# A change to a kernel

A Trainium2 kernel in raw Bass. Each change is traced through the code before it is run; then its result is given, and at the end why.

## The inputs

From the reference program:

~~~python
kernel_name = 'mk_flamingo_gated_d2_seqx_r8_f6c735'
~~~

The reference program's inputs, by name, type and shape:

~~~text
x: float32 [32, 64, 256]
ctx_512: float32 [32, 64, 64]
g_xattn: float32 [2]
g_ffn: float32 [2]
L0_xattn_q_norm_w: float32 [256]
L0_xattn_k_norm_w: float32 [64]
L0_xattn_w_out: float32 [256, 256]
L0_ffn_router_scale: float32 [256]
L0_ffn_gate_w: float32 [256, 8]
L0_ffn_gate_up: float32 [8, 256, 512]
L0_ffn_down: float32 [8, 256, 256]
L0_ffn_per_expert_scale: float32 [8]
L1_xattn_Wq: float32 [2048, 256]
L1_xattn_w_kc_q: float32 [16, 128, 192]
L1_xattn_w_kc_kv: float32 [16, 128, 64]
L1_xattn_W_qr: float32 [16, 192, 64]
L1_xattn_W_kr: float32 [16, 64, 64]
L1_xattn_Wo: float32 [256, 2048]
L1_ffn_gate_w: float32 [256, 768]
L1_ffn_up_w: float32 [256, 768]
L1_ffn_down_w: float32 [768, 256]
L1_ffn_gate_scale: float32 [768]
L1_ffn_up_scale: float32 [768]
L1_ffn_down_scale: float32 [256]
~~~

## The kernel

This version passes the check below. Parts that the changes do not touch are left out, as marked.

~~~python
import concourse.bass as bass
from concourse import mybir
from contextlib import ExitStack
FP32 = mybir.dt.float32
F32R = mybir.dt.float32r
BF16 = mybir.dt.bfloat16
I32 = mybir.dt.int32
U32 = mybir.dt.uint32
ALU = mybir.AluOpType
ACT = mybir.ActivationFunctionType
AX = mybir.AxisListType
B, S, C, DCTX = 32, 64, 256, 64
P = 128
NT = B * S // P
NBLK, TPB = NT // 4, 4
BT = TPB * P
CT = C // P
H, HD, KVH = 16, 16, 4
NE, ED = 8, 256
KD, DCQ, R = 128, 192, 64
# ... lines 21 to 30 left out
class Link:
    def __init__(self, eng, sem, base=0):
        self.eng, self.sem, self.base, self.n = eng, sem, base, 0
    def __call__(self, ins):
        ins.then_inc(self.sem, 1)
        self.n += 1
        self.eng.wait_ge(self.sem, self.base + self.n)
def rsqrt(nc, link, y, v, tmp):
    link(nc.vector.tensor_scalar(tmp.bitcast(I32), v.bitcast(I32), 1, None, ALU.logical_shift_right))
    estimate = 0x5F3759DF - (3 << 23) - (1 << 31)
    link(nc.vector.tensor_scalar(y.bitcast(I32), tmp.bitcast(I32), -1.0, float(estimate), ALU.mult, ALU.add))
    for i in range(3):
        link(nc.vector.scalar_tensor_tensor(tmp, v, 4.0 ** (3 - i), y, ALU.mult, ALU.mult))
        link(nc.vector.tensor_tensor(tmp, tmp, y, ALU.mult))
        link(nc.vector.scalar_tensor_tensor(y, tmp, -3.0, y, ALU.add, ALU.mult))
def split_passes(hi, lo):
    return ((hi[0], hi[1]), (lo[0], hi[1]), (hi[0], lo[1]))
def ln_rstd(nc, g, link, second_eps=None):
    bn, mean, var, d = g["bn"], g["mean"][:], g["var"][:], g["ta"][:, 0]
    link(nc.vector.tensor_tensor(d, bn[:, :, 1], bn[:, :, 4], ALU.subtract))
    link(nc.vector.tensor_tensor(var, bn[:, :, 2], bn[:, :, 5], ALU.add))
    nc.vector.tensor_tensor(mean, bn[:, :, 1], bn[:, :, 4], ALU.add)
# ... lines 53 to 55 left out
    link(nc.vector.scalar_tensor_tensor(var, d, 0.25, var, ALU.mult, ALU.add))
    v = g["ta"]
    if second_eps is None:
        link(nc.vector.tensor_scalar(v[:, 0], var, LN_EPS, None, ALU.add))
        rsqrt(nc, link, g["r"][:, 0], v[:, 0], g["tb"][:, 0])
    else:
        nc.vector.tensor_scalar(v[:, 0], var, LN_EPS, None, ALU.add)
        link(nc.vector.tensor_scalar(v[:, 1], var, 1.0 + second_eps, LN_EPS * second_eps, ALU.mult, ALU.add))
        rsqrt(nc, link, g["r"][:], v[:], g["tb"][:])
        link(nc.vector.tensor_tensor(v[:, 0], v[:, 0], g["r"][:, 0], ALU.mult))
        link(nc.vector.tensor_tensor(g["r2"][:], v[:, 0], g["r"][:, 1], ALU.mult))
def stack_kernel(nc, a, out):
    top = ExitStack()
    def scope(stack, phase=""):
        def sb(name, shape, dt=FP32):
            return stack.enter_context(nc.sbuf_tensor(phase + name, shape, dt))
        def pb(name, shape, dt=FP32):
            return stack.enter_context(nc.psum_tensor(phase + name, shape, dt))
        def sem(name):
            return stack.enter_context(nc.semaphore(phase + name))
        return sb, pb, sem
    with top:
        sb, _, _ = scope(top)
        g = {
            "x": sb("x_res", [P, NT, C]),
            "const": sb("const", [P, C_MASK]),
            "kvr": sb("kv_roped_dup", [P, B, DCTX]),
            "mhi": sb("m_hi", [P, CT, H * DCTX], F32R),
# ... lines 84 to 91 stand in the diff
            "dsg": sb("ffn_down_scale", [P, C]),
            "bn": sb("bn_stats", [P, NT, 6]),
            "mean": sb("mean", [P, NT]),
            "var": sb("variance", [P, NT]),
            "r": sb("rstd", [P, 2, NT]),
            "r2": sb("second_rstd", [P, NT]),
            "ta": sb("small_a", [P, 2, NT]),
            "tb": sb("small_b", [P, 2, NT]),
        }
        with ExitStack() as es:
            sbm, _, _ = scope(es)
            g["whi"] = sbm("moe_hi", [P, NE, 1536], F32R)
            g["wlo"] = sbm("moe_lo", [P, NE, 1536], F32R)
            with ExitStack() as es0:
# ... lines 106 to 108 left out
                g["kr"] = sb0("k_roped", [P, NT, DCTX])
# ... lines 110 to 124 left out
def setup_phase(nc, a, g, sb, pb, sem):
    ident = g["const"][:, C_ID:C_ID + P]
    ctx = sb("ctx_tok", [P, NT, DCTX])
    kn = sb("k_normed", [P, NT, DCTX])
    rk = sb("k_rstd", [P, NT])
    ms = sb("k_mean_sq", [P, NT])
    tmp = sb("newton", [P, NT])
    kt1 = sb("k_cos", [P, NT, DCTX])
    kt2 = sb("k_sin", [P, NT, DCTX])
# ... lines 134 to 140 left out
    gw = sb("router_w", [P, CT, NE])
    rsc = sb("router_scale", [P, CT])
    mask = sb("mask", [P, 512])
    ps_w = pb("ps_woutT", [P, 512])
# ... lines 145 to 148 left out
    with nc.Block() as block:
# ... lines 150 to 158 left out
        def _(act):
# ... lines 160 to 170 left out
            act.dma_start(gw[:], a["L0_ffn_gate_w"].rearrange("(t p) e -> p t e", p=P)).then_inc(s_small, 16)
# ... lines 172 to 180 left out
            act.activation(g["woutT"][:], ps_w[:], ACT.Copy)
# ... lines 182 to 184 left out
        def _(pe):
            pe.wait_ge(s_const, 16)
            pe.wait_ge(s_wo, 4 * 16)
            for g2 in range(2):
                for ot in range(2):
                    last = nc.tensor.transpose(ps_w[:, (2 * g2 + ot) * P:(2 * g2 + ot + 1) * P],
                                               wout[:, ot, g2 * P:(g2 + 1) * P], ident)
            last.then_inc(s_wt, 1)
        @block.vector
        def _(dve):
            link = Link(dve, s_v)
            dve.wait_ge(s_ctx, 16)
            link(nc.vector.tensor_tensor(kn[:], ctx[:], ctx[:], ALU.mult))
            link(nc.vector.tensor_reduce(ms[:], kn[:], AX.X, ALU.add))
            link(nc.vector.tensor_scalar(ms[:], ms[:], 1.0 / DCTX, RMS_EPS, ALU.mult, ALU.add))
# ... lines 200 to 203 left out
            for w, nh, cw, sw in ((qw, H, g["cqw"], g["sqw"]), (kw, KVH, ckw, skw)):
# ... lines 205 to 209 left out
            nc.vector.tensor_tensor(kt1[:], kn[:], bc(ckw[:], 1, NT), ALU.mult)
            k4, s4 = (v.rearrange("p t (h d) -> p t h d", d=HD) for v in (kn[:], kt2[:]))
            w4 = bc(skw[:].rearrange("p (h d) -> p h d", d=HD), 1, NT)
            nc.vector.tensor_tensor(s4[:, :, :, 0:8], k4[:, :, :, 8:16], w4[:, :, :, 0:8], ALU.mult)
            link(nc.vector.tensor_tensor(s4[:, :, :, 8:16], k4[:, :, :, 0:8], w4[:, :, :, 8:16], ALU.mult))
            link(nc.vector.tensor_tensor(g["kr"][:], kt1[:], kt2[:], ALU.add))
            nc.vector.tensor_copy(g["identb"][:], ident)
# ... lines 217 to 222 left out
            dve.wait_ge(s_small, 8 * 16)
            link(last)
            for t in range(CT):
                nc.vector.tensor_scalar(gw[:, t], gw[:, t], rsc[:, t:t + 1], float(C) ** -0.5,
# ... lines 227 to 234 stand in the diff
            ln_rstd(nc, g, link, RMS_EPS)
        @block.gpsimd
        def _(pool):
            link = Link(pool, s_g)
# ... lines 239 to 242 left out
            link(nc.gpsimd.tensor_tensor(g["kvr"][:, :, 0:32], g["ctxdup"][:, :, 32:64], bc(sin1[:, 0:32], 1, B), ALU.mult))
            link(nc.gpsimd.tensor_tensor(g["kvr"][:, :, 32:64], g["ctxdup"][:, :, 0:32], bc(sin1[:, 32:64], 1, B), ALU.mult))
            link(nc.gpsimd.tensor_tensor(g["kvr"][:], kv1[:], g["kvr"][:], ALU.add))
def attn0_phase(nc, a, g, sb, pb, sem):
    ident = g["const"][:, C_ID:C_ID + P]
    VW = HD + 1
    HH = H // 2
# ... lines 250 to 255 left out
    kbd = sb("k_blockdiag", [P, 4, 4, S])
    pr_ = sb("probs", [P, H, S])
    pT = sb("probsT", [P, H // 2, P])
    vbd = sb("v_blockdiag", [P, 2, KVH, 2 * VW])
    on = sb("heads_out", [P, H, HD])
    oT = sb("heads_outT", [P, 2, P])
    mx = sb("score_max", [P, H])
    rec = sb("sum_recip", [P, H])
    stage = sb("moe_stage", [P, 1536])
    ps_s = pb("ps_scores", [P, 2, 512])
    ps_pT = pb("ps_probsT", [P, H // 2, P])
    ps_qk = pb("ps_qkT", [P, 4, P])
    ps_o = pb("ps_heads", [P, 512])
    ps_oT = pb("ps_headsT", [P, 512])
    ps_y = pb("ps_y", [P, 512])
    pso = ps_o[:, 0:H * VW]
# ... lines 272 to 278 left out
    with nc.Block() as block:
        @block.sync
        def _(sp):
# ... lines 282 to 289 left out
            with sp.Fori(1, NE) as e:
# ... lines 291 to 293 left out
        def _(pool):
# ... lines 295 to 300 left out
            def repeat_k(t, first=False):
                if not first:
# ... lines 303 to 305 left out
            def values(t, first=False):
                if not first:
                    pool.wait_ge(s_pv, t)
                dst = vbd[:].rearrange("p b g (h w) -> p (b g) h w", w=VW)[:, :, :, 0:HD]
                src = g["ctxdup"][:, bass.ds(2 * t, 2), :].rearrange("p b (g d) -> p (b g) d", d=HD)
                nc.gpsimd.tensor_tensor(dst, bc(src, 2, 2), bc(bc(half, 1, 2 * KVH), 3, HD), ALU.mult).then_inc(s_vb, 1)
            def expert(e):
                pool.wait_ge(s_whi, e + 1)
                nc.gpsimd.tensor_tensor(g["wlo"][:, e, :], stage[:], g["whi"][:, e, :].bitcast(FP32),
                                        ALU.subtract).then_inc(s_wlo, 1)
            ones = vbd[:].rearrange("p b g (h w) -> p (b g) h w", w=VW)[:, :, :, HD]
            nc.gpsimd.tensor_copy(ones, bc(half, 1, 2 * KVH)).then_inc(s_v0, 1)
            repeat_k(0, first=True)
# ... lines 319 to 321 left out
            def step(t, first=False):
                repeat_k(t + 2)
                rotate(t + 2)
                values(t, first)
            step(0, first=True)
# ... lines 327 to 336 left out
        def _(dve):
            def rope_norm(t):
                nc.vector.tensor_scalar(qn[:], g["x"][:, t, :], g["mean"][:, bass.ds(t, 1)], g["r"][:, 1, bass.ds(t, 1)],
                                        ALU.subtract, ALU.mult).then_inc(s_qn, 1)
                dve.wait_ge(s_qn, t + 1)
                nc.vector.tensor_tensor(qc[:], qn[:], g["cqw"][:], ALU.mult).then_inc(s_qc, 1)
            def rope_sum(t, first=False):
                dve.wait_ge(s_qc, t + 1)
                dve.wait_ge(s_rot, 2 * (t + 1))
                if not first:
                    dve.wait_ge(s_qkT, t)
                nc.vector.tensor_tensor(qr[:], qc[:], qs[:], ALU.add).then_inc(s_qr, 1)
            def shift(t, j):
# ... lines 350 to 353 left out
                hs = slice(HH * j, HH * (j + 1))
                sv = ps_s[:, j].rearrange("p (h k) -> p h k", k=S)
                nc.vector.tensor_reduce(mx[:, hs], sv, AX.X, ALU.max).then_inc(s_mx, 1)
                dve.wait_ge(s_mx, n)
                nc.vector.tensor_tensor(pr_[:, hs], sv, bc(mx[:, hs], 2, S), ALU.subtract).then_inc(s_sh, 1)
# ... lines 359 to 364 left out
            def residual(t):
                dve.wait_ge(s_y, t + 1)
                nc.vector.scalar_tensor_tensor(g["x"][:, t, :], ps_y[:, 0:C], g["tg"][:, 0:1], g["x"][:, t, :],
                                               ALU.mult, ALU.add).then_inc(s_x, 1)
# ... lines 369 to 395 left out
        def _(act):
# ... lines 397 to 408 left out
            def probsT(t):
                act.wait_ge(s_pT, t + 1)
                nc.scalar.activation(pT[:], ps_pT[:], ACT.Copy).then_inc(s_pTe, 1)
            def headsT(t):
                act.wait_ge(s_oT, t + 1)
                nc.scalar.activation(oT[:], ps_oT[:, 0:2 * P], ACT.Copy).then_inc(s_oTe, 1)
            def expert(e):
                act.wait_ge(s_wl, 32 * (e + 1))
                nc.scalar.activation(g["whi"][:, e, :], stage[:], ACT.Copy).then_inc(s_whi, 1)
# ... lines 418 to 430 left out
            step(0, first=True)
# ... lines 432 to 439 left out
            step(15, scores=False, keys=False)
            headsT(15)
        @block.tensor
        def _(pe):
            def qkT(t):
# ... lines 445 to 447 left out
                for c in range(2):
                    nc.tensor.transpose(ps_qk[:, c], qr[:, c * P:(c + 1) * P], ident)
                for c in range(2):
                    last = nc.tensor.transpose(ps_qk[:, 2 + c], kr[:, c * P:(c + 1) * P], ident)
                last.then_inc(s_qkT, 1)
            def scores(t):
                pe.wait_ge(s_qkE, t + 1)
                for g2 in range(2):
                    nc.tensor.matmul(ps_s[:, g2], g["identb"][:], g["maskb"][:], start=True, stop=False,
                                     skip_group_check=True)
                    for b2 in range(2):
                        for ct in range(2):
                            o = ct * 256
                            last = nc.tensor.matmul(ps_s[64 * b2:64 * b2 + 64, g2, o:o + 256],
                                                    qT[64 * g2:64 * g2 + 64, ct, 64 * b2:64 * b2 + 64],
                                                    kbd[64 * g2:64 * g2 + 64, 2 * ct + b2],
                                                    start=False, stop=True, skip_group_check=True)
                    last.then_inc(s_sc, 1)
            def probsT(t):
                pe.wait_ge(s_pr, 2 * t + 2)
                for q in range(H // 2):
                    last = nc.tensor.transpose(ps_pT[:, q], pr_[:, 2 * q:2 * q + 2].rearrange("p h k -> p (h k)"), ident)
                last.then_inc(s_pT, 1)
            def heads(t):
                pe.wait_ge(s_pTe, t + 1)
                pe.wait_ge(s_vb, t + 1)
                for b2 in range(2):
                    for q in range(H // 2):
                        kvh = 2 * ((q // 2) % 2) + q // 4
                        last = nc.tensor.matmul(pso[64 * b2:64 * b2 + 64, q * 2 * VW:(q + 1) * 2 * VW],
                                                pT[:, q, 64 * b2:64 * b2 + 64], vbd[:, b2, kvh],
                                                start=True, stop=True)
                last.then_inc(s_pv, 1)
            def headsT(t):
                pe.wait_ge(s_on, t + 1)
                ov = on[:].rearrange("p (c h) d -> p c (h d)", c=2)
                for c in range(2):
                    last = nc.tensor.transpose(ps_oT[:, c * P:(c + 1) * P], ov[:, c], ident)
# ... lines 486 to 491 left out
            def step(t, first=False, next_scores=True, keys=True):
                probsT(t)
                if not first:
                    headsT(t - 1)
                if next_scores:
                    scores(t + 1)
                if not first:
# ... lines 499 to 504 left out
            scores(0)
            qkT(1)
            step(0, first=True)
            with pe.Fori(1, NT - 2) as t:
                step(t)
            step(NT - 2, keys=False)
            step(NT - 1, next_scores=False, keys=False)
            headsT(NT - 1)
            project(NT - 1)
def moe_phase(nc, a, g, sb, pb, sem):
    ident = g["const"][:, C_ID:C_ID + P]
    y = sb("y", [P, TPB, C])
    yhi = sb("yT_hi", [P, CT, BT], F32R)
    ylo = sb("yT_lo", [P, CT, BT], F32R)
    gl = sb("gelu", [P, 2, BT])
    ac = sb("act", [P, 2, BT])
    ahi = sb("act_hi", [P, 2, 2, BT], F32R)
    alo = sb("act_lo", [P, 2, 2, BT], F32R)
    lg = sb("logits", [P, TPB, NE])
    pb_ = sb("router_probs", [P, TPB, NE])
# ... lines 525 to 530 left out
    c0 = sb("comb0", [P, TPB, NE])
    c1 = sb("comb1", [P, TPB, NE])
    comb = sb("comb", [P, TPB, NE])
# ... lines 534 to 545 left out
    ps_g = [pb(f"ps_gate{f}", [P, BT]) for f in range(2)]
    ps_u = [pb(f"ps_up{f}", [P, BT]) for f in range(2)]
    ps_t = pb("ps_yT", [P, CT, BT])
    ps_d = pb("ps_down", [P, TPB, C])
    s_v = sem("dve_step")
    s_yn, s_yt, s_yh, s_yl = sem("y_normed"), sem("y_transposed"), sem("y_hi"), sem("y_lo")
    s_lg, s_rx, s_re = sem("logits_ready"), sem("router_shifted"), sem("router_exp")
    s_gu, s_gl, s_ac, s_ah, s_al = sem("gate_up_ready"), sem("gelu_ready"), sem("act_ready"), sem("act_hi"), sem("act_lo")
# ... lines 554 to 560 stand in the diff
        @block.sync
        def _(sp):
            def load(gr):
                hs = bass.ds(GH * gr, GH)
                hk = bass.ds(KD * GH * gr, KD * GH)
                sp.dma_start(wkcq[:], a["L1_xattn_w_kc_q"][hs].rearrange("h k q -> k h q")).then_inc(s_wl, 16)
                for t in range(2):
                    src = a["L1_xattn_W_qr"][hs, 96 * t:96 * t + 96, :].rearrange("h q r -> q h r")
                    sp.dma_start(wqr[:, t], src).then_inc(s_wl, 16)
                sp.dma_start(wkr[:], a["L1_xattn_W_kr"][hs].rearrange("h d r -> d h r")).then_inc(s_wl, 16)
                src = a["L1_xattn_Wq"].rearrange("(h k) c -> k h c", k=KD)[:, hs, :]
                sp.dma_start(wq[:], src).then_inc(s_wl, 16)
                sp.dma_start(wkv[:], a["L1_xattn_w_kc_kv"][hs].rearrange("h k d -> k h d")).then_inc(s_wl, 16)
                src = a["L1_xattn_Wo"].rearrange("(t o) n -> o t n", o=P)[:, :, hk]
                sp.dma_start(wo[:], src).then_inc(s_wl, 16)
# ... lines 576 to 580 left out
        def _(dve):
            def normed(k):
                for u in range(TPB):
                    t = TPB * k + u
                    nc.vector.tensor_scalar(y[:, u], g["x"][:, t, :], g["mean"][:, bass.ds(t, 1)], g["r"][:, 0, bass.ds(t, 1)],
                                            ALU.subtract, ALU.mult).then_inc(s_yn, 1)
            def low(k):
                dve.wait_ge(s_yh, k + 1)
                nc.vector.tensor_tensor(ylo[:], ps_t[:], yhi[:].bitcast(FP32), ALU.subtract).then_inc(s_yl, 1)
            def shift(k):
# ... lines 591 to 601 stand in the diff
                link(nc.vector.tensor_tensor(pb_[:], pb_[:], bc(m4[:], 2, NE), ALU.mult))
                dve.sem_inc(s_pw, 1)
                for u in range(TPB):
                    last = nc.vector.max(top8[:, u], pb_[:, u])
                link(last)
                link(nc.vector.tensor_tensor(s4[:], top8[:, :, 0], top8[:, :, 1], ALU.add))
# ... lines 608 to 613 left out
                link(nc.vector.reciprocal(m4[:], s4[:]))
                link(nc.vector.tensor_tensor(tw[:], top8[:, :, 0:2], bc(m4[:], 2, 2), ALU.mult))
                iota = bc(g["const"][:, C_IOTA:C_IOTA + NE], 1, TPB)
                for c, j in ((c0, 0), (c1, 1)):
# ... lines 618 to 624 stand in the diff
            def mix(k, e):
                for u in range(TPB):
                    t = TPB * k + u
                    if u % 2 == 0:
                        dve.wait_ge(s_dn, 2 * NE * k + (2 * e + u // 2 + 1))
                    if e:
                        dve.wait_ge(s_mix, TPB * NE * k + (TPB * (e - 1) + u + 1))
                    nc.vector.scalar_tensor_tensor(g["x"][:, t, :], ps_d[:, u], comb[:, u, e:e + 1], g["x"][:, t, :],
                                                   ALU.mult, ALU.add).then_inc(s_mix, 1)
            def statistics(k):
                for u in range(TPB):
                    t = TPB * k + u
                    dve.wait_ge(s_mix, TPB * NE * k + (TPB * (NE - 1) + u + 1))
                    nc.vector.bn_stats(g["bn"][:, t, :], g["x"][:, t, :])
            def products(k, e):
                n = MT * k + (e + 1)
                if e == 0:
                    dve.wait_ge(s_mt, n)
                    nc.vector.tensor_copy(kcqT, ps_t[0:96].rearrange("p t (h k) -> p t h k", h=GH)).then_inc(s_me, 1)
                elif e == 1:
                    dve.wait_ge(s_mt, n)
                    nc.vector.tensor_copy(a1T[:], ps_t[:, 0, 0:2 * KD].rearrange("p (h k) -> p h k", h=2)).then_inc(s_me, 1)
                elif e == 3:
                    dve.wait_ge(s_mt, n)
                    nc.vector.tensor_copy(a2[:], ps_t[:, :, 0:2 * DCTX].rearrange("p h (q d) -> p h q d", q=2)).then_inc(s_me, 1)
                elif e == 4:
                    dve.wait_ge(s_me, ME * k + 6)
                    nc.vector.tensor_tensor(g["mlo"][:, :, bass.ds(k * 256, 256)], ps_t[:, 0].rearrange("p (t n) -> p t n", t=CT),
                                            g["mhi"][:, :, bass.ds(k * 256, 256)].bitcast(FP32),
                                            ALU.subtract).then_inc(s_me, 1)
            def act_(k, e, f):
                m = 2 * NE * k + (2 * e + f + 1)
                if not isinstance(m, int):
                    m = dve.snap(m)
                dve.wait_ge(s_gl, m)
                nc.vector.tensor_tensor(ac[:, f], gl[:, f], ps_u[f][:], ALU.mult).then_inc(s_ac, 1)
                dve.wait_ge(s_ah, m)
                nc.vector.tensor_tensor(alo[:, e % 2, f], ac[:, f], ahi[:, e % 2, f].bitcast(FP32),
                                        ALU.subtract).then_inc(s_al, 1)
            def block_(k, last=False):
                for e in range(NE - 1):
                    act_(k, e + 1, 0)
                    act_(k, e + 1, 1)
                    if e == NE - 2 and not last:
# ... lines 669 to 673 left out
                if last:
                    mix(k, NE - 1)
                else:
                    shift(k + 1)
                    act_(k + 1, 0, 0)
                    router(k + 1)
                    act_(k + 1, 0, 1)
                    mix(k, NE - 1)
                statistics(k)
                if not last:
                    weights(k + 1)
# ... lines 685 to 694 stand in the diff
            block_(NBLK - 1, last=True)
        @block.scalar
        def _(act):
            def high(k):
                act.wait_ge(s_yt, k + 1)
                nc.scalar.activation(yhi[:], ps_t[:], ACT.Copy).then_inc(s_yh, 1)
            def router(k):
                act.wait_ge(s_rx, k + 1)
                nc.scalar.activation(pb_[:], lg[:], ACT.Exp).then_inc(s_re, 1)
            def products(k, e):
                n = MT * k + (e + 1)
                if e == 1:
                    act.wait_ge(s_mt, n)
                    nc.scalar.activation(krT[:], ps_t[:, 1, 0:2 * DCTX], ACT.Copy).then_inc(s_me, 1)
                elif e == 2:
                    act.wait_ge(s_mt, n)
                    nc.scalar.activation(woT, ps_t[:].rearrange("p t (h c) -> p (t h) c", h=2), ACT.Copy).then_inc(s_me, 1)
                elif e == 4:
                    act.wait_ge(s_mt, n)
                    nc.scalar.activation(g["pm"][:, bass.ds(k * 2, 2), :], ps_t[:, 1].rearrange("p (t n) -> p t n", t=2), ACT.Copy)
                    nc.scalar.activation(g["mhi"][:, :, bass.ds(k * 256, 256)], ps_t[:, 0].rearrange("p (t n) -> p t n", t=CT),
                                         ACT.Copy).then_inc(s_me, 1)
            def act_(k, e):
                for f in range(2):
                    m = 2 * NE * k + (2 * e + f + 1)
                    if not isinstance(m, int):
                        m = act.snap(m)
                    act.wait_ge(s_gu, m)
                    nc.scalar.activation(gl[:, f], ps_g[f][:], ACT.Gelu).then_inc(s_gl, 1)
                    act.wait_ge(s_ac, m)
                    nc.scalar.activation(ahi[:, e % 2, f], ac[:, f], ACT.Copy).then_inc(s_ah, 1)
            def block_(k, last=False):
                for e in range(NE - 1):
                    act_(k, e + 1)
                    products(k, e)
                if not last:
                    high(k + 1)
# ... lines 732 to 739 stand in the diff
        @block.tensor
        def _(pe):
            whi, wlo = g["whi"], g["wlo"]
            def yT(k):
                for u in range(TPB):
                    pe.wait_ge(s_yn, TPB * k + (u + 1))
                    for c in range(CT):
                        last = nc.tensor.transpose(ps_t[:, c, u * P:(u + 1) * P], y[:, u, c * P:(c + 1) * P], ident)
                last.then_inc(s_yt, 1)
# ... lines 749 to 759 stand in the diff
                    if not first:
                        pe.wait_ge(s_ac, 2 * NE * k + 2 * (e - 1) + (f + 1))
                    for ps, o in ((ps_g[f], f * P), (ps_u[f], ED + f * P)):
                        for j, (w, yy) in enumerate(split_passes((whi, yhi), (wlo, ylo))):
                            for c in range(CT):
                                last = nc.tensor.matmul(ps[:], w[:, e, c * 512 + o:c * 512 + o + P], yy[:, c],
                                                        start=(j + c == 0), stop=(j == 2 and c == 1))
                    last.then_inc(s_gu, 1)
            def down(k, e, first=False):
                pe.wait_ge(s_al, 2 * NE * k + 2 * (e + 1))
                for u in range(TPB):
                    if not first and u % 2 == 0:
                        pe.wait_ge(s_mix, TPB * NE * k + TPB * (e - 1) + (u + 2))
                    for j, (w, aa) in enumerate(split_passes((whi, ahi), (wlo, alo))):
# ... lines 774 to 776 left out
                                                    start=(j + f == 0), stop=(j == 2 and f == 1))
                    if u % 2:
                        last.then_inc(s_dn, 1)
            def products(k, e):
# ... lines 781 to 786 stand in the diff
                                                       wkcq[:, h, 96 * t:96 * t + 96], ident)
                elif e == 1:
                    pe.wait_ge(s_me, ME * k + 1)
                    for h, pr, h2 in heads:
                        for t in range(2):
                            nc.tensor.matmul(ps_t[64 * h2:64 * h2 + 64, 0, pr * KD:(pr + 1) * KD],
                                                    wqr[:, t, h], kcqT[:, t, h], start=(t == 0), stop=(t == 1))
                    for pr in range(2):
                        last = nc.tensor.transpose(ps_t[:, 1, pr * DCTX:(pr + 1) * DCTX],
                                                   wkr[:, 2 * pr:2 * pr + 2, :].rearrange("p h r -> p (h r)"),
                                                   ident[0:DCTX, 0:DCTX])
                elif e == 2:
                    pe.wait_ge(s_me, ME * k + 3)
                    for h in range(GH):
                        for ot in range(2):
                            o = (h % 2) * C + ot * P
                            last = nc.tensor.transpose(ps_t[:, h // 2, o:o + P], wo[:, ot, h * KD:(h + 1) * KD], ident)
                elif e == 3:
                    pe.wait_ge(s_me, ME * k + 4)
                    for h, pr, h2 in sorted(heads, key=lambda v: v[2]):
                        last = nc.tensor.matmul(ps_t[:, h2, pr * DCTX:(pr + 1) * DCTX], a1T[64 * h2:64 * h2 + 64, pr],
                                                krT[64 * h2:64 * h2 + 64, pr], start=True, stop=True)
                elif e == 4:
                    pe.wait_ge(s_me, ME * k + 5)
                    for h, pr, h2 in heads:
                        nc.tensor.matmul(ps_t[64 * h2:64 * h2 + 64, 1, pr * C:(pr + 1) * C], wkv[:, h], woT[:, h],
                                         start=True, stop=True)
                    for ct in range(CT):
                        for h, pr, h2 in heads:
                            o = (ct * GH + h) * DCTX
                            last = nc.tensor.matmul(ps_t[:, 0, o:o + DCTX], wq[:, h, ct * P:(ct + 1) * P], a2[:, h2, pr],
# ... lines 818 to 821 left out
            def block_(k, first=False, last=False):
                for e in range(NE):
                    if e + 1 < NE:
                        up(k, e + 1)
                        products(k, e)
                    elif not last:
                        logits(k + 1)
                        up(k + 1, 0)
                    if e == NE - 2 and not last:
                        pe.wait_ge(s_me, ME * (k + 1))
# ... lines 832 to 839 stand in the diff
            block_(NBLK - 1, last=True)
def attn1_phase(nc, a, g, sb, pb, sem):
    ident = g["const"][:, C_ID:C_ID + P]
    NP = H // 2
    HH = H // 2
# ... lines 845 to 853 stand in the diff
    mx = sb("score_max", [P, H])
    sm = sb("prob_sum", [P, H])
    rec = sb("sum_recip", [P, H])
    raw = sb("ffn_raw", [P, 3 * 1536])
    QN = 3 * 1536 // NBLK
    p2 = sb("power_of_two", [P, QN])
    rnd = sb("rounded", [P, QN])
    ps_s = pb("ps_scores", [P, 2, 512])
# ... lines 862 to 872 stand in the diff
                                   sem("ctx_in_sbuf"), sem("y_ready"))
    s_x, s_yf = sem("x_updated"), sem("y_bank_free")
    QSTEPS = 6
    with nc.Block() as block:
        @block.sync
        def _(sp):
            for j, (name, t) in enumerate((("L1_ffn_gate_w", 2), ("L1_ffn_up_w", 2), ("L1_ffn_down_w", 6))):
# ... lines 880 to 882 left out
        def _(pool):
            half = g["const"][:, C_HALF:C_HALF + 2]
            def keys(t, u, first=False):
                if not first:
                    pool.wait_ge(s_c, t - (TPB - 1))
# ... lines 888 to 893 stand in the diff
                for u in range(TPB):
                    keys(TPB * k + u, u)
        @block.vector
        def _(dve):
            def const_or_snap(n):
                return n if isinstance(n, int) else dve.snap(n)
            def normed(k):
                for u in range(TPB):
                    t = TPB * k + u
                    nc.vector.tensor_scalar(y[:, u], g["x"][:, t, :], g["mean"][:, bass.ds(t, 1)], g["r"][:, 0, bass.ds(t, 1)],
                                            ALU.subtract, ALU.mult).then_inc(s_yn, 1)
            def low(k):
                dve.wait_ge(s_yh, k + 1)
                nc.vector.tensor_tensor(ylo[:], ps_c[:], yhi[:].bitcast(FP32), ALU.subtract).then_inc(s_yl, 1)
            def ffn_weights(k):
                link = Link(dve, s_q8, k * QSTEPS)
# ... lines 910 to 912 left out
                link(nc.vector.tensor_tensor(rnd[:], w, p2[:], ALU.add))
                link(nc.vector.tensor_tensor(rnd[:], rnd[:], p2[:], ALU.subtract))
                link(nc.vector.tensor_scalar(p2[:], rnd[:], OVERFLOW, 0.0, ALU.mult, ALU.mult))
                link(nc.vector.tensor_tensor(g["wq8"][:, bass.ds(k * QN, QN)], rnd[:], p2[:], ALU.add))
                assert link.n == QSTEPS
            def shift(t, j):
                n = const_or_snap(2 * t + (j + 1))
                hs = slice(HH * j, HH * (j + 1))
                sv = ps_s[:, j].rearrange("p (h k) -> p h k", k=S)
# ... lines 922 to 924 left out
                nc.vector.tensor_tensor(z[:, hs], sv, bc(mx[:, hs], 2, S), ALU.subtract).then_inc(s_sh, 1)
            def normalise(t, j):
                n = const_or_snap(2 * t + (j + 1))
                hs = slice(HH * j, HH * (j + 1))
                dve.wait_ge(s_ex, n)
                nc.vector.tensor_reduce(sm[:, hs], z[:, hs], AX.X, ALU.add).then_inc(s_sum, 1)
# ... lines 931 to 933 left out
                nc.vector.tensor_tensor(z[:, hs], z[:, hs], bc(rec[:, hs], 2, S), ALU.mult).then_inc(s_pr, 1)
            def residual(t):
                n = const_or_snap(t + 1)
                dve.wait_ge(s_y, n)
                nc.vector.scalar_tensor_tensor(g["x"][:, t, :], ps_y[:, 0:C], g["tg"][:, 1:2], g["x"][:, t, :],
                                               ALU.mult, ALU.add).then_inc(s_x, 1)
# ... lines 940 to 951 left out
                            normalise(t + 1, j)
                    residual(t)
                    if u == 1 and not last:
                        normed(k + 1)
# ... lines 956 to 961 stand in the diff
            for j in range(2):
                shift(0, j)
                normalise(0, j)
            with dve.Fori(0, NBLK - 1) as k:
# ... lines 966 to 968 left out
        def _(act):
            def high(k):
                act.wait_ge(s_yt, k + 1)
                nc.scalar.activation(yhi[:], ps_c[:], ACT.Copy).then_inc(s_yh, 1)
# ... lines 973 to 982 stand in the diff
            def exps(t, j):
                act.wait_ge(s_sh, 2 * t + (j + 1))
                hs = slice(HH * j, HH * (j + 1))
                nc.scalar.activation(z[:, hs], z[:, hs], ACT.Exp).then_inc(s_ex, 1)
            def ctxT(t):
                act.wait_ge(s_c, t + 1)
                nc.scalar.activation(cT[:].rearrange("p q b s -> p b q s"), ps_c[:].rearrange("p b (q s) -> p b q s", q=NP),
                                     ACT.Copy).then_inc(s_ce, 1)
            def block_(k, last=False):
                for u in range(TPB):
# ... lines 993 to 995 left out
                    if u == 2 and not last:
                        high(k + 1)
                    if u == 3 and not last:
                        queries(k + 1)
# ... lines 1000 to 1015 stand in the diff
        @block.tensor
        def _(pe):
            def yT(k):
                for u in range(TPB):
                    pe.wait_ge(s_yn, TPB * k + (u + 1))
                    for c in range(CT):
                        last = nc.tensor.transpose(ps_c[:, c, u * P:(u + 1) * P], y[:, u, c * P:(c + 1) * P], ident)
                last.then_inc(s_yt, 1)
            def queries(k):
                for p in range(NP):
                    if p >= 2:
                        pe.wait_ge(s_qe, NP * k + (p - 1))
                    for j, (w, yy) in enumerate(split_passes((g["mhi"], yhi), (g["mlo"], ylo))):
                        for c in range(CT):
# ... lines 1030 to 1046 stand in the diff
                for p in range(NP):
# ... lines 1048 to 1053 stand in the diff
                                            start=True, stop=True)
                last.then_inc(s_c, 1)
            def project(t):
                pe.wait_ge(s_ce, t + 1)
                pe.wait_ge(s_yf, t + 1)
                for p in range(NP):
                    last = nc.tensor.matmul(ps_y[:, 0:C], cT[:, p].rearrange("p b s -> p (b s)"), g["pm"][:, p],
                                            start=(p == 0), stop=(p == NP - 1))
                last.then_inc(s_y, 1)
            def block_(k, last=False):
                for u in range(TPB):
                    t = TPB * k + u
                    more = not (last and u == TPB - 1)
                    un = (u + 1) % TPB
                    probsT(t)
                    if u == 2 and not last:
                        yT(k + 1)
                    if u == 3 and not last:
# ... lines 1072 to 1096 stand in the diff
def ffn_phase(nc, a, g, out, sb, pb, sem):
    ident = g["const"][:, C_ID:C_ID + P]
    wg, wu, wd = (g["wq8"][:, j * 1536:(j + 1) * 1536] for j in range(3))
    y = sb("y", [P, TPB, C])
    yhi = sb("yT_hi", [P, CT, BT], F32R)
    ylo = sb("yT_lo", [P, CT, BT], F32R)
    sg = sb("silu", [P, 2, BT])
    ac = sb("act", [P, 2, BT])
    ahi = sb("act_hi", [P, FT, BT], F32R)
    alo = sb("act_lo", [P, FT, BT], F32R)
    ot = sb("scaled", [P, TPB, C])
    ps_g = [pb(f"ps_gate{f}", [P, BT]) for f in range(2)]
    ps_u = [pb(f"ps_up{f}", [P, BT]) for f in range(2)]
    ps_t = pb("ps_yT", [P, CT, BT])
    ps_d = pb("ps_down", [P, TPB, C])
    s_v = sem("dve_step")
    s_yn, s_yt, s_yh, s_yl = sem("y_normed"), sem("y_transposed"), sem("y_hi"), sem("y_lo")
    s_gu, s_sg, s_ac, s_ah, s_al = sem("gate_up_ready"), sem("silu_ready"), sem("act_ready"), sem("act_hi"), sem("act_lo")
    s_dn, s_sc, s_x, s_out = sem("down_ready"), sem("scaled"), sem("x_final"), sem("stored")
    with nc.Block() as block:
        @block.sync
        def _(sp):
            ov = out.rearrange("(t b) s c -> t (b s) c", b=2)
            with sp.Fori(0, NT) as t:
                sp.wait_ge(s_x, t + 1)
                sp.dma_start(ov[bass.ds(t, 1)].rearrange("t p c -> (t p) c"), g["x"][:, t, :]).then_inc(s_out, 16)
            sp.wait_ge(s_out, 16 * NT)
        @block.vector
        def _(dve):
            def normed(k):
                for u in range(TPB):
                    t = TPB * k + u
                    nc.vector.tensor_scalar(y[:, u], g["x"][:, t, :], g["mean"][:, bass.ds(t, 1)], g["r"][:, 0, bass.ds(t, 1)],
                                            ALU.subtract, ALU.mult).then_inc(s_yn, 1)
            def low(k):
                dve.wait_ge(s_yh, k + 1)
                nc.vector.tensor_tensor(ylo[:], ps_t[:], yhi[:].bitcast(FP32), ALU.subtract).then_inc(s_yl, 1)
            def block_(k, last=False):
                for f in range(FT):
# ... lines 1136 to 1140 left out
                    nc.vector.tensor_tensor(alo[:, f], ac[:, f % 2], ahi[:, f].bitcast(FP32), ALU.subtract).then_inc(s_al, 1)
# ... lines 1142 to 1150 left out
                for u in range(TPB):
                    t = TPB * k + u
                    dve.wait_ge(s_sc, TPB * k + (u + 1))
                    nc.vector.tensor_tensor(g["x"][:, t, :], g["x"][:, t, :], ot[:, u], ALU.add).then_inc(s_x, 1)
            ln_rstd(nc, g, Link(dve, s_v))
# ... lines 1156 to 1161 left out
        def _(act):
            def high(k):
                act.wait_ge(s_yt, k + 1)
                nc.scalar.activation(yhi[:], ps_t[:], ACT.Copy).then_inc(s_yh, 1)
            def block_(k, last=False):
                for f in range(FT):
# ... lines 1168 to 1171 left out
                    nc.scalar.activation(ahi[:, f], ac[:, f % 2], ACT.Copy).then_inc(s_ah, 1)
# ... lines 1173 to 1179 left out
        def _(pe):
            def yT(k):
                for u in range(TPB):
                    pe.wait_ge(s_yn, TPB * k + (u + 1))
                    for c in range(CT):
                        last = nc.tensor.transpose(ps_t[:, c, u * P:(u + 1) * P], y[:, u, c * P:(c + 1) * P], ident)
                last.then_inc(s_yt, 1)
            def block_(k, last=False):
                for f in range(FT):
                    if f >= 2:
                        pe.wait_ge(s_ac, FT * k + (f - 1))
                    if f == 0:
                        pe.wait_ge(s_yl, k + 1)
                    for ps, w in ((ps_g[f % 2], wg), (ps_u[f % 2], wu)):
                        for j, yy in enumerate((yhi, ylo)):
                            for c in range(CT):
                                last_ = nc.tensor.matmul(ps[:], w[:, c * FI + f * P:c * FI + (f + 1) * P], yy[:, c],
# ... lines 1197 to 1201 left out
                for u in range(TPB):
                    for f in range(FT):
                        for j, aa in enumerate((ahi, alo)):
# ... lines 1205 to 1252 left out
~~~

## The check

Each version is built for the chip and then run in the instruction-level simulator with its race detector on. The run must end, and the outputs must be finite and agree with the reference within bounds. A version can fail by a data race, a semaphore race, a deadlock, NaN or inf, wrong values, a read of memory that it has not written, or a refusal by the build. The simulator fills memory that was never written with NaN and refuses most reads of bytes that still belong to an earlier tile.

## Change 1, to the kernel above

~~~diff
--- before.py
+++ after.py
@@ -84,8 +84,7 @@
             "mlo": sb("m_lo", [P, CT, H * DCTX], F32R),
             "pm": sb("p_out", [P, H // 2, C]),
             "tg": sb("tanh_gates", [P, 4]),
-            "gwhi": sb("router_hi", [P, CT, NE], F32R),
-            "gwlo": sb("router_lo", [P, CT, NE], F32R),
+            "gws": sb("router_hi_lo", [P, CT, 2, NE], F32R),
             "pes": sb("expert_scale", [P, NE]),
             "fgs": sb("ffn_gate_scale", [P, FT]),
             "fus": sb("ffn_up_scale", [P, FT]),
@@ -227,8 +226,9 @@
                                         ALU.mult, ALU.mult).then_inc(s_v, 1)
             link.n += CT
             dve.wait_ge(s_v, link.n)
-            link(nc.vector.tensor_copy(g["gwhi"][:], gw[:]))
-            nc.vector.tensor_tensor(g["gwlo"][:], gw[:], g["gwhi"][:].bitcast(FP32), ALU.subtract)
+            hi, lo = g["gws"][:, :, 0], g["gws"][:, :, 1]
+            link(nc.vector.tensor_copy(hi, gw[:]))
+            nc.vector.tensor_tensor(lo, gw[:], hi.bitcast(FP32), ALU.subtract)
             dve.wait_ge(s_tg, 1)
             nc.vector.tensor_scalar(g["pes"][:], g["pes"][:], g["tg"][:, 2:3], None, ALU.mult)
             nc.vector.tensor_scalar(g["dsg"][:], g["dsg"][:], g["tg"][:, 3:4], None, ALU.mult)
@@ -554,7 +554,7 @@
     s_dn, s_mix = sem("down_ready"), sem("mixed")
     s_rt, s_pw, s_wl = sem("router_step"), sem("router_wait"), sem("weights_loaded")
     s_mt, s_me = sem("products_ready"), sem("products_read")
-    STEPS = 18
+    STEPS = 20
     LOADS = 7
     MT, ME = 5, 7
     with nc.Block() as block:
@@ -591,11 +591,14 @@
                 link = Link(dve, s_rt, k * STEPS)
                 r2 = bc(g["r2"][:, bass.ds(TPB * k, TPB)], 2, NE)
                 dve.wait_ge(s_lg, k + 1)
-                link(nc.vector.tensor_tensor(lg[:], ps_t[:, 0, 0:TPB * NE].rearrange("p (u e) -> p u e", e=NE), r2, ALU.mult))
+                lv = ps_t[:, 0, 0:TPB * 2 * NE].rearrange("p (u j e) -> p j u e", j=2, e=NE)
+                link(nc.vector.tensor_tensor(c1[:], lv[:, 0], r2, ALU.mult))
+                link(nc.vector.tensor_tensor(lg[:], lv[:, 1], r2, ALU.mult))
+                link(nc.vector.tensor_tensor(lg[:], lg[:], c1[:], ALU.add))
                 link(nc.vector.tensor_reduce(m4[:], lg[:], AX.X, ALU.max))
                 nc.vector.tensor_tensor(lg[:], lg[:], bc(m4[:], 2, NE), ALU.subtract).then_inc(s_rx, 1)
             def router(k):
-                link = Link(dve, s_rt, k * STEPS + 2)
+                link = Link(dve, s_rt, k * STEPS + 4)
                 dve.wait_ge(s_re, k + 1)
                 link(nc.vector.tensor_reduce(s4[:], pb_[:], AX.X, ALU.add))
                 link(nc.vector.reciprocal(m4[:], s4[:]))
@@ -618,7 +621,7 @@
                     link(nc.vector.tensor_tensor(c[:], iota, bc(ixf[:, :, j], 2, NE), ALU.is_equal))
                     link(nc.vector.tensor_tensor(c[:], c[:], bc(tw[:, :, j], 2, NE), ALU.mult))
                 link(nc.vector.tensor_tensor(c0[:], c0[:], c1[:], ALU.add))
-                assert link.n == STEPS - 3, link.n
+                assert link.n == STEPS - 5, link.n
             def weights(k):
                 nc.vector.tensor_tensor(comb[:], c0[:], bc(g["pes"][:], 1, TPB), ALU.mult).then_inc(s_rt, 1)
                 dve.wait_ge(s_rt, STEPS * (k + 1))
@@ -685,10 +688,10 @@
             ln_rstd(nc, g, Link(dve, s_v), ROUTER_EPS)
             normed(0)
             low(0)
+            act_(0, 0, 0)
+            act_(0, 0, 1)
             shift(0)
-            act_(0, 0, 0)
             router(0)
-            act_(0, 0, 1)
             weights(0)
             with dve.Fori(0, NBLK - 1) as k:
                 block_(k)
@@ -732,8 +735,8 @@
                     router(k + 1)
                     act_(k + 1, 0)
             high(0)
+            act_(0, 0)
             router(0)
-            act_(0, 0)
             with act.Fori(0, NBLK - 1) as k:
                 block_(k)
             block_(NBLK - 1, last=True)
@@ -749,11 +752,11 @@
             def logits(k):
                 pe.wait_ge(s_yl, k + 1)
                 for u in range(TPB):
-                    parts = [(yy, ww) for yy in (yhi, ylo) for ww in (g["gwhi"], g["gwlo"])]
-                    for j, (yy, ww) in enumerate(parts):
+                    for j, yy in enumerate((yhi, ylo)):
                         for c in range(CT):
-                            last = nc.tensor.matmul(ps_t[:, 0, u * NE:(u + 1) * NE], yy[:, c, u * P:(u + 1) * P], ww[:, c],
-                                                    start=(j + c == 0), stop=(j == 3 and c == 1))
+                            last = nc.tensor.matmul(ps_t[:, 0, u * 2 * NE:(u + 1) * 2 * NE], yy[:, c, u * P:(u + 1) * P],
+                                                    g["gws"][:, c].rearrange("p j e -> p (j e)"),
+                                                    start=(j + c == 0), stop=(j + c == 2))
                 last.then_inc(s_lg, 1)
             def up(k, e, first=False):
                 for f in range(2):
@@ -781,6 +784,7 @@
                 heads = [(h, h // 2, h % 2) for h in range(GH)]
                 if e == 0:
                     pe.wait_ge(s_wl, 16 * LOADS * (k + 1))
+                    pe.wait_ge(s_rt, STEPS * k + 2)
                     for t in range(2):
                         for h in range(GH):
                             last = nc.tensor.transpose(ps_t[0:96, t, h * KD:(h + 1) * KD],
@@ -832,8 +836,9 @@
                         yT(k + 1)
                     down(k, e, first and e == 0)
             yT(0)
+            pe.wait_ge(s_yl, 1)
+            up(0, 0, first=True)
             logits(0)
-            up(0, 0, first=True)
             block_(0, first=True)
             with pe.Fori(1, NBLK - 1) as k:
                 block_(k)
@@ -845,9 +850,9 @@
     y = sb("y", [P, TPB, C])
     yhi = sb("yT_hi", [P, CT, BT], F32R)
     ylo = sb("yT_lo", [P, CT, BT], F32R)
-    qt = sb("q_tilT", [P, NP, BT])
+    qt = sb("q_tilT_blockdiag", [P, H, TPB, 2, S])
     kvbd = [sb(f"kv_blockdiag{u}", [P, 2, P]) for u in range(TPB)]
-    kvbT = sb("kv_blockdiagT", [P, 2, P])
+    kvT = sb("kvT", [P, NT, S])
     z = sb("probs", [P, H, S])
     pT = sb("probsT", [P, NP, P])
     cT = sb("ctxT", [P, NP, 2, S])
@@ -862,11 +867,10 @@
     ps_pT = pb("ps_probsT", [P, NP, P])
     ps_c = pb("ps_ctxT", [P, 2, 512])
     ps_y = pb("ps_y", [P, 512])
-    ps_k = pb("ps_kvT", [P, 512])
     s_v, s_raw, s_q8 = sem("dve_step"), sem("raw_loaded"), sem("fp8_step")
     s_yn, s_yt, s_yh, s_yl = sem("y_normed"), sem("y_transposed"), sem("y_hi"), sem("y_lo")
     s_q, s_qe = sem("q_ready"), sem("q_in_sbuf")
-    s_kb, s_kT, s_kTe = sem("kv_ready"), sem("kv_transposed"), sem("kvT_in_sbuf")
+    s_kb, s_kT, s_kTe, s_q0 = sem("kv_ready"), sem("kv_transposed"), sem("kvT_in_sbuf"), sem("q_zeroed")
     s_sc, s_mx, s_sh, s_ex, s_sum, s_rec, s_pr = (sem("scores_ready"), sem("max_ready"), sem("scores_shifted"),
                                                   sem("exp_ready"), sem("sum_ready"), sem("recip_ready"), sem("probs_ready"))
     s_pT, s_pTe, s_c, s_ce, s_y = (sem("probs_transposed"), sem("probsT_in_sbuf"), sem("ctx_ready"),
@@ -888,6 +892,7 @@
                 src = g["kvr"][:, bass.ds(2 * t, 2), :]
                 nc.gpsimd.tensor_tensor(kvbd[u][:].rearrange("p b (h d) -> p b h d", h=2), bc(src, 2, 2),
                                         bc(bc(half, 1, 2), 3, DCTX), ALU.mult).then_inc(s_kb, 1)
+            nc.gpsimd.memset(qt[:, HH:H], 0.0).then_inc(s_q0, 1)
             for u in range(TPB):
                 keys(u, u, first=True)
             with pool.Fori(1, NBLK) as k:
@@ -956,6 +961,7 @@
             dve.sem_inc(s_yf, 1)
             ln_rstd(nc, g, Link(dve, s_v))
             normed(0)
+            nc.vector.memset(qt[:, 0:HH], 0.0).then_inc(s_q0, 1)
             low(0)
             dve.wait_ge(s_raw, 48)
             ffn_weights(0)
@@ -973,10 +979,11 @@
             def queries(k):
                 for p in range(NP):
                     act.wait_ge(s_q, NP * k + (p + 1))
-                    nc.scalar.activation(qt[:, p], ps_c[:, p % 2], ACT.Copy).then_inc(s_qe, 1)
-            def kvT(t):
-                act.wait_ge(s_kT, t + 1)
-                nc.scalar.activation(kvbT[:], ps_k[:, 0:2 * P], ACT.Copy).then_inc(s_kTe, 1)
+                    for h2 in range(2):
+                        for b in range(2):
+                            src = ps_c[64 * h2:64 * h2 + 64, p % 2].rearrange("p (u b s) -> p u b s", u=TPB, b=2)[:, :, b]
+                            last = nc.scalar.activation(qt[64 * b:64 * b + 64, 2 * p + h2, :, b], src, ACT.Copy)
+                    last.then_inc(s_qe, 1)
             def probsT(t):
                 act.wait_ge(s_pT, t + 1)
                 nc.scalar.activation(pT[:], ps_pT[:], ACT.Copy).then_inc(s_pTe, 1)
@@ -1000,16 +1007,15 @@
                     if more:
                         exps(t + 1, 0)
                     ctxT(t)
-                    if not (last and u >= 2):
-                        kvT(t + 2)
                     if more:
                         exps(t + 1, 1)
+            act.wait_ge(s_kT, 1)
+            nc.scalar.activation(kvT[:].rearrange("p (q t) s -> p q (t s)", q=NP), ps_pT[:], ACT.Copy).then_inc(s_kTe, 1)
             high(0)
+            act.wait_ge(s_q0, 2)
             queries(0)
-            kvT(0)
             exps(0, 0)
             exps(0, 1)
-            kvT(1)
             with act.Fori(0, NBLK - 1) as k:
                 block_(k)
             block_(NBLK - 1, last=True)
@@ -1030,17 +1036,11 @@
                             last = nc.tensor.matmul(ps_c[:, p % 2], w[:, c, p * P:(p + 1) * P], yy[:, c],
                                                     start=(j + c == 0), stop=(j == 2 and c == 1))
                     last.then_inc(s_q, 1)
-            def kvT(t, u):
-                pe.wait_ge(s_kb, t + 1)
-                for b2 in range(2):
-                    last = nc.tensor.transpose(ps_k[:, b2 * P:(b2 + 1) * P], kvbd[u][:, b2], ident)
-                last.then_inc(s_kT, 1)
-            def scores(u, j):
-                for p in range(4 * j, 4 * j + 4):
-                    for b2 in range(2):
-                        c = u * P + 64 * b2
-                        last = nc.tensor.matmul(ps_s[64 * b2:64 * b2 + 64, j, (p % 4) * P:(p % 4 + 1) * P],
-                                                qt[:, p, c:c + 64], kvbT[:, b2], start=True, stop=True)
+            def scores(t, u, j):
+                for h in range(HH * j, HH * (j + 1)):
+                    last = nc.tensor.matmul(ps_s[:, j, (h % HH) * S:(h % HH + 1) * S],
+                                            qt[:, h, u].rearrange("p b s -> p (b s)"), kvT[:, t],
+                                            start=True, stop=True)
                 last.then_inc(s_sc, 1)
             def probsT(t):
                 pe.wait_ge(s_pr, 2 * t + 2)
@@ -1048,6 +1048,7 @@
                     last = nc.tensor.transpose(ps_pT[:, p], z[:, 2 * p:2 * p + 2].rearrange("p h k -> p (h k)"), ident)
                 last.then_inc(s_pT, 1)
             def ctxT(t, u):
+                pe.wait_ge(s_kb, t + 1)
                 pe.wait_ge(s_pTe, t + 1)
                 for b2 in range(2):
                     last = nc.tensor.matmul(ps_c[:, b2], kvbd[u][:, b2], pT[:, :, 64 * b2:64 * b2 + 64],
@@ -1072,25 +1073,24 @@
                         queries(k + 1)
                         pe.wait_ge(s_qe, NP * (k + 2))
                     if more:
-                        pe.wait_ge(s_kTe, t + 2)
-                        scores(un, 0)
+                        scores(t + 1, un, 0)
                     if u == 2 and not last:
                         pe.wait_ge(s_yl, k + 2)
                     ctxT(t, u)
                     if more:
-                        scores(un, 1)
-                    if not (last and u >= 2):
-                        kvT(t + 2, (u + 2) % TPB)
+                        scores(t + 1, un, 1)
                     project(t)
+            for t in range(NT):
+                last = nc.tensor.transpose(ps_pT[:, t // 2, (t % 2) * S:(t % 2 + 1) * S],
+                                           g["kvr"][0:S, 2 * t:2 * t + 2].rearrange("p b d -> p (b d)"), ident[0:S, 0:S])
+            last.then_inc(s_kT, 1)
             yT(0)
             pe.wait_ge(s_yl, 1)
             queries(0)
-            kvT(0, 0)
             pe.wait_ge(s_kTe, 1)
             pe.wait_ge(s_qe, NP)
-            scores(0, 0)
-            scores(0, 1)
-            kvT(1, 1)
+            scores(0, 0, 0)
+            scores(0, 0, 1)
             with pe.Fori(0, NBLK - 1) as k:
                 block_(k)
             block_(NBLK - 1, last=True)
~~~

### Trace

1. The hunks, in order.
- Globals: `gwhi` and `gwlo` become `gws` [P, CT, 2, NE], F32R, 128 bytes per partition, as before.
- Setup: `hi` and `lo` are slices of `gws`.
- MoE constants: `STEPS` goes from 18 to 20.
- `shift`: two PSUM reads and one add through `c1`. The `router` base becomes +4 and its assert `STEPS - 5`.
- MoE prologues (DVE, ACT, PE): expert 0's gate/up and activation move before the router.
- `logits`: N=16 per tile, 64 columns of `ps_t` bank 0.
- `products` e==0: a new wait on `s_rt`.
- attn1 buffers: `qt` becomes [P, 16, 4, 2, 64], `kvbT` becomes `kvT` [P, 16, 64], `ps_k` goes, `s_q0` is added.
- attn1 engines: memsets on Pool and DVE, four ACT copies per pair, one `kvT` copy, PE transposes into `ps_pT`, new `scores`, and the `s_kb` wait moves to `ctxT`.

2. Setup. `link(nc.vector.tensor_copy(hi, gw[:]))` completes before `lo` reads `hi.bitcast(FP32)`. Both halves of `gws` are written in F32R before the Block ends, and the reader is in a later phase. Each operand is [P, 2, 8] with steps 16 and 1. Closed.

3. Do the `logits` sums agree? For each u the pairs (j,c) are (0,0), (0,1), (1,0), (1,1). `start` holds at 0 only and `stop` at j+c==2 only. Columns 16u..16u+7 hold (yhi+ylo)·hi and 16u+8..16u+15 hold (yhi+ylo)·lo. By the Trainium skill's PSUM page, `first_mm` clears a whole bank's bits but not its data. The groups run one after another, so an earlier finished group keeps its values. `lv` views (u j e) as (j u e), so `lv[:, 0]` is the hi part [P, 4, 8]. The sum r2·hi + r2·lo is the old four-product result. Each multiply has one PSUM input, since `r2` is in SBUF.

4. The `s_rt` count. `shift` links 3 + 1 = 4. `router` starts at 4 and links 15 (the old 18 − 3 = 15, the new 20 − 5 = 15), reaching 19. `weights` adds one for 20, and waits for `STEPS * (k + 1)` = 20. At k=1 the base is 20. Agreed.

5. Is `c1` free as scratch in `shift(k+1)`? Its last reader in `router(k)` is `link(... c0[:], c0[:], c1[:] ...)`, which waits for completion. Router k+1 rewrites `c1` after step 3 has been waited for. `weights` reads only `c0`. `lg` was last read by ACT's Exp, which `dve.wait_ge(s_re, k + 1)` covers. Free.

6. MoE prologue, k=0.
- PE: `yT(0)`, wait `s_yl` 1, `up(0,0)` raises `s_gu` to 2, then `logits(0)`.
- ACT: `high(0)`, then `act_(0,0)`: `s_gu` ≥ 1, `s_gl` 1, wait `s_ac` 1, `s_ah` 1, then the same for 2, then `router(0)`.
- DVE: `low(0)`, both `act_` calls, then `shift(0)` on `s_lg` 1, raising `s_rx`, then `router(0)`.
No cycle: `up(0,0)` needs only `s_yl`. `logits(0)` overwrites `ps_t` after `low(0)` has read it, by the same `s_yl`.

7. With `act_` before `shift(0)`, can `products(0,0)` overwrite logits that DVE still reads? `up(0,1)` now waits only for `s_ac` 1 and 2, which precede `shift(0)`. The new `pe.wait_ge(s_rt, STEPS * k + 2)` needs 2, the completion of both `lv` reads. That closes it. For k=1 the value is 22, reached in `shift(1)`, which needs only `s_lg` 2; PE issues `logits(1)` in the block before. Middle and last trips hold.

8. Space in attn1. `qt` is 16·4·2·64·4 = 32768 bytes, up 16384; `kvT` is 4096, up 3072. The printed attn1 buffers sum to about 93 KB. The printed globals are near 55 KB, with an unseen `const` and `wq8`; if `wq8` is fp32 it is 18432 bytes. If the MoE weights' `es` scope has ended, that leaves tens of KiB below 208 KiB. The allocation lines are left out. PSUM falls: `ps_s` 2, `ps_pT` 2, `ps_c` 2, `ps_y` 1, seven banks.

9. `kvT` contents. For t=5, PE transposes `g["kvr"][0:S, 10:12]`, [64, 128], with a 64×64 identity into `ps_pT[:, 2, 64:128]`, [128, 64]. So partition 64b+d holds key s of batch 10+b. ACT's view `"p (q t) s -> p q (t s)"` puts q=2, second half, at t=5. Are rows 0..63 enough where the old code used all 128? `kvbd` selects rows by `half` from a tensor named `kv_roped_dup`; both halves carry the same 64 tokens, so the top half holds every key. The rope tables' duplication is in lines left out.

10. Ordering on `ps_pT`: 16 transposes, `s_kT` 1, ACT copy, `s_kTe` 1, PE wait. `probsT(0)` overwrites `ps_pT` only after that wait. `kvT` is read by `scores` after the same wait. Ordered.

11. `qt` contents. `ps_c[:, p % 2]` has head 2p+h2 on partitions 64·h2 and tokens as (u b s). ACT writes `qt[64b:64b+64, 2p+h2, :, b]`, [64, 4, 64], from a matching [64, 4, 64]. Input and output may start at different partitions (64 to 0). The Trainium skill's Vector page tracks input and output quadrants separately; for ACT it states no rule. Both starts are quadrant boundaries. The other diagonal blocks must be zero: Pool clears heads 8..15, DVE 0..7, and ACT's `act.wait_ge(s_q0, 2)` needs both increments, in either order. Later blocks rewrite only the same diagonal blocks, so the zeros last.

12. `scores(t, u, j)`: stationary `qt[:, h, u]` is [128, 128] and moving `kvT[:, t]` is [128, 64]. Rows (b s) multiply batch b's keys only. Output column (h%8)·64 in bank j matches `"p (h k)"` in `shift`. Each h is one matmul with start and stop, so cleared bits do no harm. `t + 1` is a loop expression as an integer index, as `g["x"][:, t, :]` is on DVE; here it is a PE operand. In `Fori(0, 3)` it reaches at most 12; the last block is static, to 15. In bounds.

13. Does ACT overwrite `qt` while PE still reads it? `queries(1)` is issued by PE at u=3, after `scores(3, 3, 1)`. The Trainium skill's TensorE page says MATMULs complete in program order, so `s_q` 9 implies the scores are done. Bank reuse: p=2 waits `s_qe` 1, raised by the fourth copy of p=0; the Trainium skill gives ACT's queue as strict FIFO, so the first three reads are behind it.

14. Waits removed with `kvT(t)`. `s_kTe` t+2 guarded `kvbT` only, now gone. `s_kb` guarded `kvbd`; `ctxT` now waits for t+1. Pool's `keys(4, 0)` waits `s_c` 1, which is `ctxT(0)`, the only reader left of `kvbd[0]`. Totals: 16 increments, last wait 16. `ps_s` bank j at t+1 follows `probsT(t)` and its `s_pr` 2t+2, hence after `shift(t, j)`. `ps_c` is guarded by `project`'s `s_ce` wait as before.

15. attn1 prologue for a cycle: ACT waits `s_kT` (PE's first work, no wait), then `s_yt`, then `s_q0`. DVE's memset stands before `low(0)`, so it does not wait on ACT. PE waits `s_yl`, then `s_qe` 8. Everything advances.

16. No fault found. The riskiest new access is the overwrite of the logits by `products(0,0)`, closed by the `s_rt` wait. What is left open is the PE operand at a loop-held address and ACT's partition-shifting copies, where nothing printed refuses them. The forecast is a pass.

Verdict before the run: it passes the check (chance of passing: 82 in 100).

### Result

The version passed the check.

## Why change 1 passed

A near version failed with a data race:

~~~text
PsumBankConflict: PSUM bank conflict (core 0): PE WRITE(moe_ps_yT) and the earlier DVE READ(moe_ps_yT) both use PSUM bank 4, partitions 0-31, and nothing orders them: the earlier instruction is DVE instruction #280 and engine PE is only synchronized with DVE instructions through #277.
Prior Instruction I-1000 : DVE TensorTensor wait:S[moe_router_step]>=1 out=[dt.float32@moe_logits_set:[[32, 128], [1, 32]]] in=[dt.float32@moe_ps_yT_set+8:[[1024, 128], [16, 4], [1, 8]], dt.float32@second_rstd_set:[[16, 128], [1, 4], [0, 8]]] op=AluOpType.mult  update:S[moe_router_step]++1
[cut]
~~~

From that version to this one:

~~~diff
--- before.py
+++ after.py
@@ -785,4 +785,5 @@
                 if e == 0:
                     pe.wait_ge(s_wl, 16 * LOADS * (k + 1))
+                    pe.wait_ge(s_rt, STEPS * k + 2)
                     for t in range(2):
                         for h in range(GH):
@@ -1048,4 +1049,5 @@
                 last.then_inc(s_pT, 1)
             def ctxT(t, u):
+                pe.wait_ge(s_kb, t + 1)
                 pe.wait_ge(s_pTe, t + 1)
                 for b2 in range(2):
~~~

The place most likely to break was the MoE prologue. `products(0, 0)` has PE transpose into `ps_t`, whose first bank holds the logits that `shift(0)` reads.

In the older order `shift(0)` came before `act_(0, 0, 0)`. `up(0, 1)` waits for `s_ac` 1 and 2, so that wait also put the one logits read of that version before PE's next writes to `ps_t`. The change runs both `act_` calls first, so `s_ac` no longer covers the reads.

`pe.wait_ge(s_rt, STEPS * k + 2)` restores the order: the two linked multiplies that read `lv` raise `s_rt` to 1 and 2.

The near version lacks that wait, and its message fits. The other line that differs, `pe.wait_ge(s_kb, t + 1)`, is in the later attn1 phase, where it orders Pool's writes of `kvbd` before `ctxT`; the message does not concern it. DVE instruction #280 waits for `moe_router_step` ≥ 1 and reads `moe_ps_yT` at offset 8, so it is the `lv[:, 1]` multiply. PE is synchronized only through #277, which fits the second `s_ac` increment: counting back from #280, #279 is the `lv[:, 0]` multiply and #278 the second `alo` subtraction. Later blocks run `shift(k + 1)` before `act_(k + 1, 0, 0)`, so the gap is the first trip's.

The deciding rule is the message's: a PE write and a DVE read of one bank and the same partitions need an ordering. The Trainium skill's PSUM page states the same for the chip, where such a collision raises an error. No run on a chip is shown.

The trace in hindsight. The forecast was right, and step 7 decided it: it asked about this overwrite and closed it with the `s_rt` wait. Its value of 22 for k=1 recounts.

Step 8 has one wrong figure, "near 55 KB" for the printed globals: without `const` they come to 51,360 bytes. The 93 KB and seven-bank totals hold. Step 2 gives every operand the steps 16 and 1, which is true of `hi` and `lo`; `gw` has steps 8 and 1. Step 14 says that `s_kTe` t+2 guarded `kvbT` only; it also kept PE's `kvT(t + 2)` from overwriting `ps_k` before ACT had read it, but `ps_k` is gone too. Neither slip changes the forecast.

Step 8 also rested on left-out allocation lines and step 9 on left-out rope tables. The pass settles, for the build and simulator, that the space fits, that `kvr[0:S]` gives correct keys within the bounds, that PE accepts the loop-held index, and that ACT may copy to other start partitions. It settles none of these for a chip.

To carry over. When a prologue is reordered so that work signalling PE moves ahead of a PSUM read, check whether that signal was also what ordered the read before PE's next write to the bank, and count the value of the replacement wait.
